# A change to a kernel

A Trainium2 kernel in Tile. Each change is traced through the code before it is run; then its result is given, and at the end why.

## The inputs

From the reference program:

~~~python
kernel_name = 'mk_prb_d2_jaxref_r8_0c3c84'
~~~

The reference program's inputs, by name, type and shape:

~~~text
L0_attn_x: float32 [8, 512, 128]
L0_attn_Q: float32 [64, 128, 16]
L0_attn_K: float32 [64, 128, 16]
L0_attn_V: float32 [64, 128, 16]
L0_attn_W: float32 [128, 64, 16]
L0_ffn_router_weight: float32 [32, 128]
L0_ffn_e_score_bias: float32 [32]
L0_ffn_gate_up_proj: float32 [32, 128, 128]
L0_ffn_down_proj: float32 [32, 128, 64]
L0_ffn_shared_gate_w: float32 [128, 128]
L0_ffn_shared_up_w: float32 [128, 128]
L0_ffn_shared_down_w: float32 [128, 128]
L1_attn_norm_w: float32 [128]
L1_attn_Wq: float32 [128, 128]
L1_attn_Wk: float32 [128, 64]
L1_attn_Wv: float32 [128, 64]
L1_attn_Wo: float32 [128, 128]
L1_attn_gate: float32 []
L1_attn_log_temperature: float32 []
L1_ffn_qweights: int32 [6, 128, 128]
L1_ffn_scales: float32 [6, 128, 8]
L1_ffn_biases: float32 [6, 128]
L1_ffn_lora_a: float32 [6, 32, 128]
L1_ffn_lora_b: float32 [6, 128, 32]
L1_ffn_ln_gamma: float32 [3, 128]
L1_ffn_ln_beta: float32 [3, 128]
~~~

## The kernel

This version passes the check below. Parts that the changes do not touch are left out, as marked.

~~~python
import math
from contextlib import ExitStack, contextmanager
import concourse.bass as bass
import concourse.tile as tile
from concourse import mybir
from concourse._compat import with_exitstack
from concourse.masks import make_causal_mask, make_identity
F32 = mybir.dt.float32
I32 = mybir.dt.int32
U32 = mybir.dt.uint32
AF = mybir.ActivationFunctionType
ALU = mybir.AluOpType
AX = mybir.AxisListType
P = 128
B, L, D = 8, 512, 128
NT = L // P
TT = B * NT
LN_EPS = 1e-5
H0, DK0 = 16, 64
NPAIR = H0 // 2
E, I_E, TOP_K = 32, 64, 6
XW = D + E
NH = 2
TH = TT // NH
NS, GS = 128, 8
NG = NS // GS
SCATTERS = 8
FIRST_SLOTS = 27
assert TH * P * TOP_K + E * (P - 1) < (NS + 1) * P
NEG_PAD = -3.0e38
TAKEN = -3.2e38
H1, KV1, DK1 = 4, 2, 32
RMS_EPS = 1e-6
L2_EPS2 = 1e-24
NBLK, GROUP, RANK = 3, 16, 32
MASKED = -1.0e30
HUGE = 3.0e38
@with_exitstack
def kernel_body(ctx: ExitStack, tc: tile.TileContext, a: dict, out: bass.AP):
    nc = tc.nc
    const = ctx.enter_context(tc.tile_pool(name="const", bufs=1))
    work = ctx.enter_context(tc.tile_pool(name="work", bufs=2))
    small = ctx.enter_context(tc.tile_pool(name="small", bufs=6))
    banks = {}
    @contextmanager
    def psum(**bufs):
        assert sum(bufs.values()) <= 8
        with tc.tile_pool(name="ps", bufs=1, space=bass.MemoryType.PSUM) as pool:
            outer, banks["pool"], banks["bufs"] = dict(banks), pool, bufs
            yield
            banks.clear()
            banks.update(outer)
    def bank(tag, name):
        return banks["pool"].tile([P, 512], F32, tag=tag, name=name, bufs=banks["bufs"][tag])
    def bank_a(name):
        return bank("a", name)
    def bank_b(name):
        return bank("b", name)
    def bank_c(name):
        return bank("c", name)
    x_b, x_in = [], a["x"].rearrange("b (t p) d -> b p t d", p=P)
    for b in range(B):
        t = const.tile([P, NT, D], F32, name=f"x_{b}", tag=f"x_{b}")
        nc.sync.dma_start(out=t, in_=x_in[b])
        x_b.append(t)
    def load(name, shape, src, dtype=F32, pool=const, eng=None):
        t = pool.tile(shape, dtype, name=f"{name}_sb", tag=f"{name}_sb", bufs=1)
        (eng or nc.scalar).dma_start(out=t, in_=src)
        return t
    layer0, layer1, token_rows = ExitStack(), ExitStack(), ExitStack()
    xp = token_rows.enter_context(tc.tile_pool(name="xe", bufs=1, side="right"))
    rows = ctx.enter_context(tc.tile_pool(name="rows", bufs=1, space=bass.MemoryType.DRAM))
    w0 = layer0.enter_context(tc.tile_pool(name="w0", bufs=1))
    wq = load("wq", [P, H0 * DK0], a["Q"], pool=w0)
    wk = load("wk", [P, H0 * DK0], a["K"], pool=w0)
    wv = load("wv", [P, H0 * DK0], a["V"], pool=w0)
    wz = load("wz", [P, NPAIR, D], a["W"].rearrange("(c p) d -> p c d", p=P), pool=w0)
    wr = load("wr", [P, E], a["router"], pool=w0)
    ebias = load("ebias", [P, E], a["ebias"].partition_broadcast(P), pool=w0)
    wsgu = load("wsgu", [P, 2, P], a["shared_gu"], pool=w0)
    wsd = load("wsd", [P, D], a["shared_down"], pool=w0)
    ident = const.tile([P, P], F32, name="ident")
    make_identity(nc, ident)
    mask = const.tile([P, L], F32, name="mask")
    nc.gpsimd.memset(mask, 0.0)
    make_causal_mask(nc, mask[:, L - P :], MASKED)
    neg_half = const.tile([P, 32], F32, name="neg_half")
    nc.gpsimd.memset(neg_half, -0.5)
    ones = w0.tile([P, P], F32, name="ones")
    nc.gpsimd.memset(ones, 1.0)
    earlier = w0.tile([P, P], F32, name="earlier")
# ... lines 92 to 95 left out
    number_i = w0.tile([P, 1], I32, name="number_i")
    nc.gpsimd.iota(number_i, pattern=[[0, 1]], base=0, channel_multiplier=1)
    number = w0.tile([P, 1], F32, name="number")
    nc.vector.tensor_copy(number, number_i)
    def inv_sqrt(dst, src, scale, eps, lower=None):
        n = src.free_size()
        t = small.tile([P, n], F32, name="isq", tag="isq")
        if lower is None:
            nc.vector.tensor_scalar(t, src, scale, eps, ALU.mult, ALU.add)
        else:
            nc.vector.tensor_scalar(t, src, scale, lower, ALU.mult, ALU.max)
        nc.gpsimd.tensor_tensor(dst, t, neg_half[:, :n], ALU.pow)
    def ln_stats(rows):
        n = len(rows)
        mv = small.tile([P, n, 2], F32, name="mv", tag="mv")
        for t, r in enumerate(rows):
            st = small.tile([P, 6], F32, name="bn", tag="bn")
            nc.vector.bn_stats(st, r)
            nc.vector.bn_aggr(mv[:, t, :], st)
        rstd = small.tile([P, n], F32, name="rstd", tag="rstd")
        inv_sqrt(rstd, mv[:, :, 1], 1.0, LN_EPS)
        return mv, rstd
    def normalised(dst, src, mv, rstd, t):
        nc.vector.tensor_scalar(
            dst, src, mv[:, t, 0:1], rstd[:, t : t + 1], ALU.subtract, ALU.mult
        )
    def transposed(dst, src, copy):
        ps = bank_b("tp")
        for t in range(NT):
            nc.tensor.transpose(ps[:, t * P : (t + 1) * P], src[:, t, :], ident)
        copy(dst, ps)
    stage = ExitStack()
    stage.enter_context(psum(b=4))
    tmp = stage.enter_context(tc.tile_pool(name="tmp", bufs=1))
    norm_w = load("norm_w", [P, 1], a["norm_w"], pool=tmp)
    wqkv_in = load("wqkv", [P, 256], a["wqkv"], pool=tmp)
    wo = load("wo", [P, D], a["wo"])
    gate = load("gate", [P, 1], a["gate"].partition_broadcast(P))
    logt = load("logt", [P, 1], a["logt"].partition_broadcast(P), pool=tmp)
    qw = load("qw", [P, 2 * NBLK, D], a["qweights"].rearrange("n o d -> o n d"), I32, pool=tmp)
    qs = load("qs", [P, 2 * NBLK, D // GROUP], a["scales"].rearrange("n o g -> o n g"), pool=tmp)
# ... lines 137 to 139 left out
    bias_col = load("bias_col", [P, 2 * NBLK], a["biases_t"])
    gamma = load("gamma", [P, NBLK], a["gamma"])
    beta = load("beta", [P, NBLK], a["beta"])
    zero = w0.tile([P, 2 * XW], F32, name="zero")
    nc.gpsimd.memset(zero, 0.0)
    xs, ys = [], []
    for h in range(NH):
        xs.append(rows.tile([NS * P, XW], F32, name=f"xs_{h}", tag=f"xs_{h}"))
        ys.append(rows.tile([NS * P, D], F32, name=f"ys_{h}", tag=f"ys_{h}"))
        flat = xs[h].rearrange("(p c r) w -> c p r w", p=P, c=NS // 32)
        for c in range(NS // 32):
            nc.scalar.dma_start(
                out=flat[c].rearrange("p (r two) w -> p r (two w)", two=2),
                in_=zero[:, None, :].to_broadcast([P, 16, 2 * XW]),
            )
    nc.vector.tensor_scalar_mul(wz, wz, 1.0 / H0)
    nc.vector.tensor_scalar_mul(wsd, wsd, 0.5)
    xe = xp.tile([P, TT, XW], F32, name="xe")
    xnT = []
    for b in range(B):
        mv, rstd = ln_stats([x_b[b][:, t, :] for t in range(NT)])
        xn = xe[:, b * NT : (b + 1) * NT, :D]
        for t in range(NT):
            normalised(xn[:, t, :], x_b[b][:, t, :], mv, rstd, t)
        xt = w0.tile([P, L], F32, name=f"xnT_{b}", tag=f"xnT_{b}")
        transposed(xt, xn, nc.scalar.copy)
        xnT.append(xt)
    slot_ids = w0.tile([1, NH * NS], I32, name="slot_ids")
    index = w0.tile([P, TT, TOP_K], U32, name="index")
    with tc.tile_pool(name="route", bufs=1) as rp:
        ex = rp.tile([P, TT, E], F32, name="ex")
        half = TT // 2
        for g in range(2):
            lg = bank_b("lg").rearrange("p (t e) -> p t e", e=E)
            for t in range(half):
                b, tb = divmod(g * half + t, NT)
                nc.tensor.matmul(
                    lg[:, t, :], lhsT=xnT[b][:, tb * P : (tb + 1) * P], rhs=wr,
                    start=True, stop=True,
                )
            mx = rp.tile([P, half], F32, name="mx", tag="mx", bufs=2)
            nc.vector.tensor_reduce(mx, lg, AX.X, ALU.max)
            nc.vector.tensor_tensor(
                ex[:, g * half : (g + 1) * half, :], lg,
# ... lines 184 to 186 left out
        rs = rp.tile([P, TT], F32, name="rs")
        nc.vector.tensor_reduce(rs, ex, AX.X, ALU.add)
        nc.vector.reciprocal(rs, rs)
        rw = rp.tile([P, TT, E], F32, name="rw")
        nc.vector.tensor_tensor(rw, ex, rs[:, :, None].to_broadcast([P, TT, E]), ALU.mult)
        cor = rp.tile([P, TT, E + 2], F32, name="cor")
# ... lines 193 to 196 left out
        top = rp.tile([P, TT, 8], F32, name="top")
        left = rp.tile([P, TT, E + 2], F32, name="left")
        for t in range(TT):
            nc.vector.max(top[:, t, :], cor[:, t, :E])
        nc.gpsimd.memset(top[:, :, TOP_K:], NEG_PAD)
        for t in range(TT):
            nc.vector.match_replace(left[:, t, :], top[:, t, :], cor[:, t, :], TAKEN)
        nc.vector.tensor_tensor(ex, left[:, :, :E], cor[:, :, :E], ALU.not_equal)
        nc.vector.tensor_tensor(rw, rw, ex, ALU.mult)
        ts = rp.tile([P, TT], F32, name="ts")
        nc.vector.tensor_reduce(ts, rw, AX.X, ALU.add)
        nc.vector.tensor_scalar_max(ts, ts, 1e-12)
        nc.vector.reciprocal(ts, ts)
        nc.vector.tensor_tensor(
            xe[:, :, D:], rw, ts[:, :, None].to_broadcast([P, TT, E]), ALU.mult
        )
        sums = ex.rearrange("p (h t) e -> p h t e", h=NH)
        for s in (1, 2, 4, 8):
            longer = rp.tile([P, NH, TH, E], F32, name="sums", tag="sums", bufs=2)
            nc.gpsimd.tensor_copy(longer[:, :, :s], sums[:, :, :s])
            nc.vector.tensor_tensor(
                longer[:, :, s:], sums[:, :, s:], sums[:, :, : TH - s], ALU.add
            )
            sums = longer
        counts = bank_b("counts")[:, : NH * E].rearrange("p (h e) -> p h e", h=NH)
        ranks = []
        for h in range(NH):
            rank = bank_b("rank")
            nc.tensor.matmul(
                rank, lhsT=earlier, rhs=ex[:, h * TH : (h + 1) * TH, :].rearrange("p t e -> p (t e)"),
                start=True, stop=False,
            )
# ... lines 229 to 236 left out
        whole = rp.tile([P, NH, E], I32, name="whole")
        nc.vector.tensor_scalar(whole, counts, float(P - 1), None, ALU.add)
        nc.vector.tensor_scalar(whole, whole, 7, None, ALU.arith_shift_right)
        slots = rp.tile([P, NH, E], F32, name="slots")
        nc.vector.tensor_copy(slots, whole)
        ends = slots
        for s in (1, 2, 4, 8, 16):
            longer = rp.tile([P, NH, E], F32, name="ends", tag="ends", bufs=2)
# ... lines 245 to 249 left out
        base = rp.tile([P, NH, E], F32, name="base")
        nc.vector.tensor_tensor(base, ends, slots, ALU.subtract)
        nc.vector.tensor_scalar(base, base, float(P), 1.0, ALU.mult, ALU.add)
        for h in range(NH):
            nc.vector.tensor_tensor(
                rw[:, h * TH : (h + 1) * TH, :], ranks[h],
                base[:, h, None, :].to_broadcast([P, TH, E]), ALU.add,
            )
        nc.vector.tensor_tensor(rw, rw, ex, ALU.mult)
        for t in range(TT):
            nc.vector.max(top[:, t, :], rw[:, t, :])
        nc.vector.tensor_scalar(index, top[:, :, :TOP_K], -1.0, None, ALU.add)
        before = rp.tile([P, NH, E], F32, name="before")
        nc.vector.tensor_tensor(
            before, number[:, None, :].to_broadcast([P, NH, E]), ends, ALU.is_ge
        )
        owner = rp.tile([P, NH], F32, name="owner")
        nc.vector.tensor_reduce(owner, before, AX.X, ALU.add)
        owner_i = rp.tile([P, NH], I32, name="owner_i")
        nc.vector.tensor_scalar(owner_i, owner, float(E - 1), None, ALU.min)
        owners = rows.tile([NH, NS], I32, name="owners")
        nc.sync.dma_start(out=owners.rearrange("h s -> s h"), in_=owner_i)
        nc.sync.dma_start(out=slot_ids, in_=owners.rearrange("(o h) s -> o (h s)", o=1))
    wqkv = const.tile([P, 256], F32, name="wqkv")
    nc.vector.tensor_scalar_mul(wqkv, wqkv_in, norm_w)
    tscale = const.tile([P, 1], F32, name="tscale")
    nc.scalar.activation(tscale, logt, AF.Exp)
    bias1 = const.tile([P, NBLK, D], F32, name="bias1")
    first_row = const.tile([P, P], F32, name="first_row")
# ... lines 279 to 284 left out
    for n in range(2 * NBLK):
        w = work.tile([P, D // GROUP, GROUP], F32, name="deq", tag="deq", bufs=2)
# ... lines 287 to 296 left out
        wt = const.tile([P, D], F32, name=f"wT_{n}", tag=f"wT_{n}")
# ... lines 298 to 300 left out
    STEPS = ((3,), (2, 0), (1,))
    N0 = B * NPAIR
    load_of = {"dve": 0.0, "act": 0.0}
    def evacuate(dst, src, n, scale=None):
        dve, act = 0.16 + n * 1.04e-3, 0.2 + n * 0.75e-3
        if load_of["dve"] + dve <= load_of["act"] + act:
            load_of["dve"] += dve
            if scale is None:
                nc.vector.tensor_copy(dst, src)
            else:
                nc.vector.tensor_scalar_mul(dst, src, scale)
        else:
            load_of["act"] += act
            if scale is None:
                nc.scalar.copy(dst, src)
            else:
                nc.scalar.mul(dst, src, scale)
    att0 = ExitStack()
    ap = att0.enter_context(tc.tile_pool(name="att0", bufs=2))
    att0.enter_context(psum(s=3, t=2, y=1, m=2))
    qk, vals, probs, pts, ssums, yts, scores = {}, {}, {}, {}, {}, {}, {}
    divided, shared = {}, {}
    def project_qk(n, which):
        b, c = divmod(n, NPAIR)
        ps = bank("m", "qk_ps")
        w = (wq, wk)[which]
        nc.tensor.matmul(
            ps, lhsT=w[:, c * P : (c + 1) * P], rhs=xnT[b], start=True, stop=True
        )
        t = ap.tile([P, L], F32, name="qkT", tag=f"qkT{which}")
        evacuate(t, ps, L, None if which else 1.0 / D)
        qk[n, which] = t
    def project_v(b, g, t):
        if t == 0:
            vals[b, g] = ap.tile([P, NT, 512], F32, name="vs", tag="vs")
        ps = bank("m", "v_ps")
        nc.tensor.matmul(
            ps, lhsT=xnT[b][:, t * P : (t + 1) * P], rhs=wv[:, g * 512 : (g + 1) * 512],
            start=True, stop=True,
        )
        evacuate(vals[b, g][:, t, :], ps, 512)
    def spans(step):
        off = 0
        for i in STEPS[step]:
            yield i, off, (i + 1) * P
            off += (i + 1) * P
    def scores_of(n, step):
        qT, kT = qk[n, 0], qk[n, 1]
        sc = [bank("s", "sc") for _ in range(2)]
        for i, off, w in spans(step):
            for j in range(2):
                r = slice(j * DK0, (j + 1) * DK0)
                nc.tensor.matmul(
                    sc[j][:, off : off + w], lhsT=qT[r, i * P : (i + 1) * P],
                    rhs=kT[r, :w], start=True, stop=True,
                )
        neg = ap.tile([P, 2, L], F32, name="neg", tag="neg")
        nmax = small.tile([P, 4], F32, name="nmax", tag="nmax")
        for k, (i, off, w) in enumerate(spans(step)):
            for j in range(2):
                nc.vector.tensor_tensor_reduce(
                    out=neg[:, j, off : off + w], in0=sc[j][:, off : off + w],
                    in1=mask[:, L - w :], scale=-1.0, scalar=HUGE, op0=ALU.add,
                    op1=ALU.min, accum_out=nmax[:, 2 * k + j : 2 * k + j + 1],
                )
                load_of["dve"] += 0.24 + w * 1.06e-3
        scores[n, step] = neg, nmax
    def exponentials(n, step):
        b, c = divmod(n, NPAIR)
        if (c, step) == (0, 0):
            ssums[b] = ap.tile([P, 2, NPAIR, NT], F32, name="ssum", tag="ssum")
        neg, nmax = scores.pop((n, step))
        pr = ap.tile([P, 2, L], F32, name="pr", tag="pr")
        for k, (i, off, w) in enumerate(spans(step)):
            for j in range(2):
                nc.scalar.activation(
                    pr[:, j, off : off + w], neg[:, j, off : off + w], AF.Exp,
                    bias=nmax[:, 2 * k + j : 2 * k + j + 1], scale=-1.0,
                    accum_out=ssums[b][:, j, c, i : i + 1],
                )
                load_of["act"] += 0.46 + w * 0.86e-3
        probs[n, step] = pr
    def transposes(n, step):
        if step == 0:
            pts[n] = ap.tile([P, 2, 4 * NT, P], F32, name="pT", tag="pT")
        pr, pt = probs.pop((n, step)), pts[n]
        blocks = 2 if step == 2 else 4
        first = STEPS[step][0]
        tp = [bank("t", "pt_ps") for _ in range(1 if step == 2 else 2)]
        for j in range(2):
            ps, at = (tp[0], j * 2) if step == 2 else (tp[j], 0)
            for k in range(blocks):
                nc.tensor.transpose(
                    ps[:, (at + k) * P : (at + k + 1) * P], pr[:, j, k * P : (k + 1) * P],
                    ident,
                )
            if step != 2:
                evacuate(
                    pt[:, j, first :: NT, :], ps.rearrange("p (k q) -> p k q", q=P), 512
                )
        if step == 2:
            evacuate(
                pt[:, :, first : first + 2 * NT : NT, :],
                tp[0].rearrange("p (j k q) -> p j k q", j=2, q=P), 512,
            )
    def values(n):
        b, c = divmod(n, NPAIR)
        pt, vs = pts.pop(n), vals[b, c // 4]
        y = bank("y", "yps")
        for k, lo, hi, i in ((0, 1, 4, 1), (0, 14, 15, 0), (1, 5, 8, 1), (2, 10, 12, 2), (3, 15, 16, 3)):
            for j in range(2):
                h = (2 * c + j) % 8
                nc.tensor.matmul(
                    y[j * DK0 : (j + 1) * DK0, i * P : (i + hi - lo) * P],
                    lhsT=vs[:, k, h * DK0 : (h + 1) * DK0],
                    rhs=pt[:, j, lo:hi, :].rearrange("p s q -> p (s q)"),
                    start=(lo == 1), stop=(k == NT - 1),
                )
        yts[n] = ap.tile([P, L], F32, name="yT", tag="yT", bufs=11)
        evacuate(yts[n], y, L)
    def divisors(b):
        rinv = ap.tile([P, 2 * NPAIR * NT], F32, name="rinv", tag="rinv")
        nc.vector.reciprocal(rinv, ssums.pop(b).rearrange("p j c i -> p (j c i)"))
        ps = bank("m", "rT_ps")
        nc.tensor.transpose(ps[: 2 * NPAIR * NT, :P], rinv, ident)
        rT = ap.tile([2 * NPAIR * NT, P], F32, name="rT", tag="rT", bufs=1)
        nc.vector.tensor_copy(rT, ps[: 2 * NPAIR * NT, :P])
        sums = rows.tile([2, NPAIR, L], F32, name=f"sums_{b}", tag=f"sums_{b}")
        nc.sync.dma_start(
            out=sums.rearrange("j c (i q) -> (j c i) q", q=P), in_=rT
        )
        for c in range(0, NPAIR, 2):
            rb = divided[b, c] = ap.tile([P, 2, L], F32, name="rb", tag="rb")
            for j in range(2):
                nc.sync.dma_start(
                    out=rb[j * DK0 : (j + 1) * DK0],
                    in_=sums[j, c : c + 2].partition_broadcast(DK0),
                )
    def divide(b, c):
        rb = divided.pop((b, c))
        for i in range(2):
            yt = yts[b * NPAIR + c + i]
            nc.vector.tensor_tensor(yt, yt, rb[:, i, :], ALU.mult)
            load_of["dve"] += 0.69
    def shared_expert(b):
        ps = [bank("m", "sgu_ps") for _ in range(2)]
        for k in range(2):
            nc.tensor.matmul(ps[k], lhsT=wsgu[:, k, :], rhs=xnT[b], start=True, stop=True)
        shared[b] = ap.tile([P, L], F32, name="hs", tag="hs", bufs=1)
        gated(shared[b], *ps)
    def gated(dst, g_ps, u_ps):
        th = ap.tile([P, L], F32, name="th", tag="th", bufs=1)
        nc.scalar.activation(th, g_ps, AF.Tanh, scale=0.5)
        nc.vector.scalar_tensor_tensor(th, th, 1.0, g_ps, ALU.add, ALU.mult)
        nc.vector.tensor_tensor(dst, th, u_ps, ALU.mult)
        load_of["act"] += 0.6
        load_of["dve"] += 1.4
    def output(b):
        z = bank("m", "z").rearrange("p (t d) -> p t d", d=D)
        hs = shared.pop(b)
        for t in range(NT):
# ... lines 462 to 468 left out
            )
        for c in range(NPAIR):
            del yts[b * NPAIR + c]
        nc.vector.tensor_tensor(x_b[b], x_b[b], z, ALU.add)
        load_of["dve"] += 0.75
    landed = [nc.alloc_semaphore(f"landed_{k}") for k in range(SCATTERS)]
    rounds = [0]
    def scatter(moves, last):
        with tc.tile_critical(no_gpsimd_drain=True):
            rounds[0] += 1
            for sem, (t, k) in zip(landed, moves, strict=True):
                nc.gpsimd.indirect_dma_start(
                    xs[t // TH], bass.IndirectOffsetOnAxis(index[:, t, k : k + 1], 0),
                    xe[:, t, :], None,
                ).then_inc(sem, 16)
            for sem in landed:
                nc.gpsimd.wait_ge(sem, 16 * rounds[0])
            if last:
                used = range(landed[0].num, landed[-1].num + 1)
                assert len(used) == len(landed)
                nc.gpsimd.dma_reset(used)
                nc.gpsimd.sem_clear(used)
    def expert_slots(h, g):
        at = g * GS * P
        xg = gp.tile([P, GS, D], F32, name="xg", tag="xg")
        nc.sync.dma_start(
            out=xg, in_=xs[h][at : at + GS * P, :D].rearrange("(s p) d -> p s d", p=P)
        )
        wg = gp.tile([P, GS, 2 * I_E], F32, name="wg", tag="wg")
        wd = gp.tile([P, GS // 2, D], F32, name="wd", tag="wd")
        wt = gp.tile([P, GS], F32, name="wt", tag="wt")
        for s in range(GS):
            at_s = h * NS + g * GS + s
            e = nc.sync.value_load(slot_ids[0:1, at_s : at_s + 1], min_val=0, max_val=E - 1)
            nc.sync.dma_start(
                out=wg[:, s, :], in_=a["gate_up"][bass.DynSlice(e, 1)].rearrange("o d f -> d (o f)")
            )
            half = slice((s % 2) * I_E, (s % 2 + 1) * I_E)
            nc.sync.dma_start(
                out=wd[half, s // 2, :],
                in_=a["down"][bass.DynSlice(e, 1)].rearrange("o i d -> i (o d)"),
            )
            nc.sync.dma_start(
                out=wt[:, s : s + 1],
                in_=xs[h][at + s * P : at + (s + 1) * P, bass.DynSlice(e + D, 1)],
            )
        yield
        xt = gp.tile([P, GS, P], F32, name="xt", tag="xt", bufs=1)
        for k in range(2):
            ps = bank("m", "xt_ps")
            for s in range(4):
                nc.tensor.transpose(ps[:, s * P : (s + 1) * P], xg[:, 4 * k + s, :], ident)
            evacuate(xt[:, 4 * k : 4 * k + 4, :].rearrange("p s q -> p (s q)"), ps, L)
            yield
        g_ps, u_ps = bank("m", "g_ps"), bank("m", "u_ps")
        for k, ps in enumerate((g_ps, u_ps)):
            for s in range(GS):
                half = slice((s % 2) * I_E, (s % 2 + 1) * I_E)
                nc.tensor.matmul(
                    ps[half, s // 2 * P : (s // 2 + 1) * P],
                    lhsT=wg[:, s, k * I_E : (k + 1) * I_E], rhs=xt[:, s, :],
                    start=(s < 2), stop=(s >= GS - 2),
                )
        hm = gp.tile([P, L], F32, name="hm", tag="hm")
        gated(hm, g_ps, u_ps)
        yield
        yg = gp.tile([P, GS, D], F32, name="yg", tag="yg", bufs=1)
        y_ps = [bank("m", "ye_ps") for _ in range(2)]
        for s in range(GS):
            half = slice((s % 2) * I_E, (s % 2 + 1) * I_E)
            nc.tensor.matmul(
                y_ps[s % 2][:, s // 2 * P : (s // 2 + 1) * P],
                lhsT=hm[half, s // 2 * P : (s // 2 + 1) * P], rhs=wd[half, s // 2, :],
                start=True, stop=True,
            )
        for j in range(2):
            nc.vector.scalar_tensor_tensor(
                yg[:, j::2, :], y_ps[j].rearrange("p (s d) -> p s d", d=D), 0.5,
                wt[:, j::2, None].to_broadcast([P, GS // 2, D]), ALU.mult, ALU.mult,
            )
            load_of["dve"] += 0.75
        nc.sync.dma_start(
            out=ys[h][at : at + GS * P].rearrange("(s p) d -> p s d", p=P), in_=yg
        )
    def gather(t, k):
        b, tb = divmod(t, NT)
        nc.gpsimd.indirect_dma_start(
            x_b[b][:, tb, :], None, ys[t // TH],
            bass.IndirectOffsetOnAxis(index[:, t, k : k + 1], 0), compute_op=ALU.add,
        )
    experts = ExitStack()
    beside = {}
    def plan(tick, place, job, *args):
        beside.setdefault((tick, place), []).append((job, args))
    def run(tick, place):
        for job, args in beside.pop((tick, place), ()):
            job(*args)
    def other(tick):
        n, k = divmod(tick, 3)
        b, c = divmod(n, NPAIR)
        if k < 2:
            if n + 1 < N0:
                project_qk(n + 1, k)
        elif c < 4:
            project_v(b, 1, c)
        elif b + 1 < B:
            project_v(b + 1, 0, c - 4)
    for b in range(B):
        end = 3 * NPAIR * (b + 1)
        plan(end - 7, 1, shared_expert, b)
        plan(end + 1, 2, divisors, b)
        for c in range(0, NPAIR, 2):
            plan(end + 5 + c // 2, 0, divide, b, c)
        plan(end + 10, 2, output, b)
    moves = [(t, k) for t in range(TT) for k in range(TOP_K)]
    sections = {
        1 + i // SCATTERS: moves[i : i + SCATTERS] for i in range(0, len(moves), SCATTERS)
    }
    for h in range(NH):
        for g in range(NG):
            first = 3 * (FIRST_SLOTS + h * NG + g)
            parts = expert_slots(h, g)
            for tick, place in ((-6, 2), (0, 0), (0, 1), (1, 0), (2, 0)):
                plan(first + tick, place, next, parts, None)
        moves = [
            (t, k) for b in range(h * B // 2, (h + 1) * B // 2) for k in range(TOP_K)
            for t in range(b * NT, (b + 1) * NT)
        ]
        for i, (t, k) in enumerate(moves):
            plan(3 * (FIRST_SLOTS + (h + 1) * NG) + 3 + i // 2, 2, gather, t, k)
    ticks = 3 * N0 + 12
    for n in range(ticks // 3):
        if n in sections:
            scatter(sections.pop(n), not sections)
            if not sections:
                token_rows.close()
                gp = experts.enter_context(tc.tile_pool(name="slots", bufs=2, side="right"))
        with tc.manual_schedule():
            if n == 0:
                for t in range(NT):
# ... lines 609 to 612 left out
            for tick in range(3 * n, 3 * n + 3):
                if tick + 1 < 3 * N0:
                    scores_of(*divmod(tick + 1, 3))
                run(tick, 0)
                if tick < 3 * N0:
                    exponentials(*divmod(tick, 3))
                if 0 < tick <= 3 * N0:
                    transposes(*divmod(tick - 1, 3))
                run(tick, 1)
                if tick < 3 * N0:
                    other(tick)
                if tick >= 4 and (tick - 4) % 3 == 0 and (tick - 4) // 3 < N0:
                    values((tick - 4) // 3)
                run(tick, 2)
    with tc.manual_schedule():
        for tick, place in sorted(beside):
            run(tick, place)
    att0.close()
    layer0.close()
    experts.close()
    xnT1 = [None] * B
    w1 = ctx.enter_context(tc.tile_pool(name="w1", bufs=1, side="right"))
    pp = layer1.enter_context(tc.tile_pool(name="prep1", bufs=1, side="right"))
    heads1, vals1, scores, probs, pts, ssums, yts = {}, {}, {}, {}, {}, {}, {}
    nqk = H1 + KV1
    def transposed1(src, name, pool, bufs=1):
        ps = bank("m", "tp")
        for t in range(NT):
            nc.tensor.transpose(ps[:, t * P : (t + 1) * P], src[:, t, :], ident)
        dst = pool.tile([P, L], F32, name=name, tag=name, bufs=bufs)
        evacuate(dst, ps, L)
        return dst
    def prepared(b):
        mv = small.tile([P, NT, 2], F32, name="mv1", tag="mv1")
        for t in range(NT):
            st = small.tile([P, 6], F32, name="bn", tag="bn")
# ... lines 649 to 651 left out
        rstd = small.tile([P, NT], F32, name="rstd1", tag="rstd1")
        inv_sqrt(rstd, mv[:, :, 1], 1.0, LN_EPS)
        yield
        xn = pp.tile([P, NT, D], F32, name="xn1", tag="xn1", bufs=2)
# ... lines 656 to 661 left out
        ms = small.tile([P, NT], F32, name="ms", tag="ms")
        nc.vector.tensor_tensor(ms, mv[:, :, 1], rstd, ALU.mult)
        nc.vector.tensor_tensor(ms, ms, rstd, ALU.mult)
        rms = small.tile([P, NT], F32, name="rms", tag="rms")
        inv_sqrt(rms, ms, 1.0, RMS_EPS)
        yield
        xt = xnT1[b] = transposed1(xn, f"xnT1_{b}", w1)
        nc.gpsimd.tensor_tensor(x_b[b], x_b[b], xn, ALU.add)
        yield
        qkv = pp.tile([P, NT, 256], F32, name="qkv", tag="qkv", bufs=4)
# ... lines 672 to 685 left out
        sq = pp.tile([P, NT, nqk * DK1], F32, name="sqk", tag="sqk")
# ... lines 687 to 690 left out
        s2 = small.tile([P, NT, nqk], F32, name="s2", tag="s2")
# ... lines 692 to 695 left out
        rn = small.tile([P, NT, nqk], F32, name="rn", tag="rn")
# ... lines 697 to 703 left out
        qn = pp.tile([P, NT, H1, DK1], F32, name="qn", tag="qn")
# ... lines 705 to 707 left out
        kn = pp.tile([P, NT, H1, DK1], F32, name="kn", tag="kn")
# ... lines 709 to 719 left out
    PARTS = 8
    with (
        tc.tile_pool(name="att1", bufs=2) as ap,
        psum(s=4, t=2, m=2),
        tc.manual_schedule(),
    ):
        def scores_of(b, step):
# ... lines 727 to 735 left out
            neg = ap.tile([P, H1, L], F32, name="neg", tag="neg")
            nmax = small.tile([P, 2 * H1], F32, name="nmax", tag="nmax")
# ... lines 738 to 746 left out
        def exponentials(b, step):
            if step == 0:
                ssums[b] = ap.tile([P, NT, H1], F32, name="ssum", tag="ssum")
            neg, nmax = scores.pop((b, step))
            pr = ap.tile([P, H1, L], F32, name="pr", tag="pr")
# ... lines 752 to 760 left out
        def transposes(b, step):
            if step == 0:
                pts[b] = ap.tile([P, H1, 4 * NT, P], F32, name="pT", tag="pT")
            pr, pt = probs.pop((b, step)), pts[b]
            blocks = 2 if step == 2 else 4
            first = STEPS[step][0]
            for h in range(0, H1, 4 // blocks):
                ps = bank("t", "pt_ps")
                for k in range(4):
                    j, kt = divmod(k, blocks)
                    nc.tensor.transpose(
                        ps[:, k * P : (k + 1) * P], pr[:, h + j, kt * P : (kt + 1) * P], ident
                    )
                if step == 2:
                    evacuate(
                        pt[:, h : h + 2, first : first + 2 * NT : NT, :],
                        ps.rearrange("p (j k q) -> p j k q", j=2, q=P), 512,
                    )
                else:
                    evacuate(
                        pt[:, h, first :: NT, :], ps.rearrange("p (k q) -> p k q", q=P), 512
                    )
        def values(b):
            pt, qkv = pts.pop(b), vals1.pop(b)
            rinv = small.tile([P, NT, H1], F32, name="rinv", tag="rinv")
            nc.vector.reciprocal(rinv, ssums.pop(b))
            wide = ap.tile([P, NT, H1, DK1], F32, name="wide", tag="wide", bufs=1)
            nc.gpsimd.tensor_copy(wide, rinv[:, :, :, None].to_broadcast([P, NT, H1, DK1]))
            y = bank("m", "y1_ps")
            for k, lo, hi, i in ((0, 1, 4, 1), (0, 14, 15, 0), (1, 5, 8, 1), (2, 10, 12, 2), (3, 15, 16, 3)):
                for h in range(H1):
                    c0 = (nqk + h * KV1 // H1) * DK1
                    nc.tensor.matmul(
                        y[h * DK1 : (h + 1) * DK1, i * P : (i + hi - lo) * P],
                        lhsT=qkv[:, k, c0 : c0 + DK1],
                        rhs=pt[:, h, lo:hi, :].rearrange("p s q -> p (s q)"),
                        start=(lo == 1), stop=(k == NT - 1),
                    )
            rT = transposed1(wide.rearrange("p t h d -> p t (h d)"), "rT1", ap)
            yT = ap.tile([P, L], F32, name="yT1", tag="yT1")
            nc.vector.tensor_tensor(yT, y, rT, ALU.mult)
            load_of["dve"] += 0.69
            yts[b] = yT
        def output(b):
            yT = yts.pop(b)
            z = bank("m", "z1").rearrange("p (t d) -> p t d", d=D)
            for t in range(NT):
                nc.tensor.matmul(
                    z[:, t, :], lhsT=yT[:, t * P : (t + 1) * P], rhs=wo, start=True, stop=True
                )
            nc.vector.scalar_tensor_tensor(x_b[b], z, gate, x_b[b], ALU.mult, ALU.add)
            load_of["dve"] += 0.75
        slots = {}
# ... lines 814 to 817 left out
        def advance(slot):
            for b in slots.pop(slot, ()):
                next(ahead[b], None)
# ... lines 821 to 823 left out
        for tick in range(3 * B + 3):
# ... lines 825 to 843 left out
    with (
        tc.tile_pool(name="ffn1", bufs=3) as fp,
        psum(y=3, t=3, o=2),
        tc.manual_schedule(),
    ):
        hidden = dict(enumerate(xnT1))
        state = {}
        def linear(n, b):
# ... lines 852 to 863 left out
            nmr = small.tile([P, NT], F32, name="nmr", tag="nmr")
# ... lines 865 to 869 left out
        def norm(n, b):
            yv, mv, rstd, nmr = state[n, b]
            yn = fp.tile([P, NT, D], F32, name="yn", tag="yn")
# ... lines 873 to 883 left out
        def gelu(n, b):
            yn = state[n, b]
            ps = bank("t", "yn_ps")
            for t in range(NT):
                nc.tensor.transpose(ps[:, t * P : (t + 1) * P], yn[:, t, :], ident)
            gT = fp.tile([P, L], F32, name="gT", tag="gT")
            nc.scalar.activation(
                gT, ps, AF.Gelu, bias=beta[:, n : n + 1], scale=gamma[:, n : n + 1]
            )
            load_of["act"] += 0.8
            state[n, b] = gT
        def summed(n, b):
            o_ps = bank("o", "o_ps")
            nc.tensor.matmul(o_ps, lhsT=wT[2 * n + 1], rhs=state.pop((n, b)), start=True, stop=True)
            hN = fp.tile([P, L], F32, name="hN", tag="hN", bufs=B + 2)
            nc.vector.scalar_tensor_tensor(
                hN, o_ps, bias_col[:, 2 * n + 1 : 2 * n + 2], hidden[b], ALU.add, ALU.add
            )
            load_of["dve"] += 0.7
            hidden[b] = hN
        def stored(b):
            ps = bank("t", "fin")
            for t in range(NT):
                nc.tensor.transpose(
                    ps[:, t * P : (t + 1) * P], hidden[b][:, t * P : (t + 1) * P], ident
                )
            o = fp.tile([P, NT, D], F32, name="o", tag="o")
            nc.vector.tensor_tensor(
                o.rearrange("p t d -> p (t d)"), ps, x_b[b].rearrange("p t d -> p (t d)"), ALU.add
            )
            load_of["dve"] += 0.7
            nc.sync.dma_start(out=out_t[b], in_=o)
        items = [(n, b) for n in range(NBLK) for b in range(B)]
        parts = (linear, norm, gelu, summed)
        for tick in range(len(items) + 4):
# ... lines 919 to 923 left out
def kernel(**inputs):
    import numpy as np
    import concourse.bacc as bacc
    from concourse.bass_utils import run_bass_kernel_spmd
    i = {k: np.asarray(v) for k, v in inputs.items()}
    gu = i["L0_ffn_gate_up_proj"].reshape(E, 2, I_E, D)
    laid = {
        "x": i["L0_attn_x"],
        "Q": i["L0_attn_Q"].transpose(1, 2, 0).reshape(D, -1),
        "K": i["L0_attn_K"].transpose(1, 2, 0).reshape(D, -1),
        "V": i["L0_attn_V"].transpose(1, 2, 0).reshape(D, -1),
        "W": i["L0_attn_W"].transpose(2, 1, 0).reshape(-1, D),
        "router": i["L0_ffn_router_weight"].T,
        "ebias": i["L0_ffn_e_score_bias"],
        "gate_up": gu.transpose(0, 3, 1, 2).reshape(E, D, 2 * I_E),
        "down": i["L0_ffn_down_proj"].transpose(0, 2, 1),
        "shared_gu": np.stack([i["L0_ffn_shared_gate_w"].T, i["L0_ffn_shared_up_w"].T], 1),
        "shared_down": i["L0_ffn_shared_down_w"].T,
        "norm_w": i["L1_attn_norm_w"].reshape(D, 1),
        "wqkv": np.concatenate([i["L1_attn_Wq"], i["L1_attn_Wk"], i["L1_attn_Wv"]], 1),
        "wo": i["L1_attn_Wo"],
        "gate": i["L1_attn_gate"].reshape(1),
        "logt": i["L1_attn_log_temperature"].reshape(1),
        "qweights": i["L1_ffn_qweights"],
        "scales": i["L1_ffn_scales"],
# ... lines 949 to 957 left out
    for name, v in laid.items():
        v = np.ascontiguousarray(v)
        arrays[f"in_{name}"] = v
        args[name] = nc.dram_tensor(
            f"in_{name}", v.shape, mybir.dt.from_np(v.dtype), kind="ExternalInput"
        ).ap()
    out = nc.dram_tensor("out_0", (B, L, D), F32, kind="ExternalOutput").ap()
# ... lines 965 to 969 left out
~~~

## The check

Each version is built for the chip and then run in the instruction-level simulator with its race detector on. The run must end, and the outputs must be finite and agree with the reference within bounds. A version can fail by a data race, a semaphore race, a deadlock, NaN or inf, wrong values, a read of memory that it has not written, or a refusal by the build. The simulator fills memory that was never written with NaN and refuses most reads of bytes that still belong to an earlier tile. Tile gives a tile its slot at its first write; tiles of one tag take their slots in the order in which the code first writes them, while other ready work may be reordered; a deadlock over slots is found when the kernel is built.

## Change 1, to the kernel above

~~~diff
--- before.py
+++ after.py
@@ -24,8 +24,8 @@
 TH = TT // NH
 NS, GS = 128, 8
 NG = NS // GS
-SCATTERS = 8
-FIRST_SLOTS = 27
+SCATTERS = 12
+FIRST_SLOTS = (16, 32)
 assert TH * P * TOP_K + E * (P - 1) < (NS + 1) * P
 NEG_PAD = -3.0e38
 TAKEN = -3.2e38
@@ -67,8 +67,12 @@
         t = pool.tile(shape, dtype, name=f"{name}_sb", tag=f"{name}_sb", bufs=1)
         (eng or nc.scalar).dma_start(out=t, in_=src)
         return t
-    layer0, layer1, token_rows = ExitStack(), ExitStack(), ExitStack()
-    xp = token_rows.enter_context(tc.tile_pool(name="xe", bufs=1, side="right"))
+    layer0, layer1 = ExitStack(), ExitStack()
+    token_rows = [ExitStack(), ExitStack()]
+    xps = [
+        s.enter_context(tc.tile_pool(name=f"xe_{h}", bufs=1, side="right"))
+        for s, h in zip(token_rows, reversed(range(NH)))
+    ]
     rows = ctx.enter_context(tc.tile_pool(name="rows", bufs=1, space=bass.MemoryType.DRAM))
     w0 = layer0.enter_context(tc.tile_pool(name="w0", bufs=1))
     wq = load("wq", [P, H0 * DK0], a["Q"], pool=w0)
@@ -140,30 +144,37 @@
     bias_col = load("bias_col", [P, 2 * NBLK], a["biases_t"])
     gamma = load("gamma", [P, NBLK], a["gamma"])
     beta = load("beta", [P, NBLK], a["beta"])
-    zero = w0.tile([P, 2 * XW], F32, name="zero")
+    zero = w0.tile([P, XW], F32, name="zero")
     nc.gpsimd.memset(zero, 0.0)
     xs, ys = [], []
     for h in range(NH):
         xs.append(rows.tile([NS * P, XW], F32, name=f"xs_{h}", tag=f"xs_{h}"))
         ys.append(rows.tile([NS * P, D], F32, name=f"ys_{h}", tag=f"ys_{h}"))
-        flat = xs[h].rearrange("(p c r) w -> c p r w", p=P, c=NS // 32)
-        for c in range(NS // 32):
-            nc.scalar.dma_start(
-                out=flat[c].rearrange("p (r two) w -> p r (two w)", two=2),
-                in_=zero[:, None, :].to_broadcast([P, 16, 2 * XW]),
-            )
+    def clear(h, parts):
+        v = xs[h].rearrange("(c p r) w -> c p r w", p=P, r=16)
+        for c in parts:
+            nc.sync.dma_start(
+                out=v[c], in_=zero[:, None, :].to_broadcast([P, 16, XW])
+            )
+    for h in range(NH):
+        clear(h, range(NS // 16))
     nc.vector.tensor_scalar_mul(wz, wz, 1.0 / H0)
     nc.vector.tensor_scalar_mul(wsd, wsd, 0.5)
-    xe = xp.tile([P, TT, XW], F32, name="xe")
+    xe = [
+        xp.tile([P, TH, XW], F32, name=f"xe_{h}", tag=f"xe_{h}")
+        for h, xp in enumerate(reversed(xps))
+    ]
     xnT = []
     for b in range(B):
         mv, rstd = ln_stats([x_b[b][:, t, :] for t in range(NT)])
-        xn = xe[:, b * NT : (b + 1) * NT, :D]
+        h, t0 = divmod(b * NT, TH)
+        xn = xe[h][:, t0 : t0 + NT, :D]
         for t in range(NT):
             normalised(xn[:, t, :], x_b[b][:, t, :], mv, rstd, t)
         xt = w0.tile([P, L], F32, name=f"xnT_{b}", tag=f"xnT_{b}")
         transposed(xt, xn, nc.scalar.copy)
         xnT.append(xt)
+    slot_rows = rows.tile([NH, NS, E], F32, name="slot_rows")
     slot_ids = w0.tile([1, NH * NS], I32, name="slot_ids")
     index = w0.tile([P, TT, TOP_K], U32, name="index")
     with tc.tile_pool(name="route", bufs=1) as rp:
@@ -207,9 +218,11 @@
         nc.vector.tensor_reduce(ts, rw, AX.X, ALU.add)
         nc.vector.tensor_scalar_max(ts, ts, 1e-12)
         nc.vector.reciprocal(ts, ts)
-        nc.vector.tensor_tensor(
-            xe[:, :, D:], rw, ts[:, :, None].to_broadcast([P, TT, E]), ALU.mult
-        )
+        for h in range(NH):
+            ht = slice(h * TH, (h + 1) * TH)
+            nc.vector.tensor_tensor(
+                xe[h][:, :, D:], rw[:, ht, :], ts[:, ht, None].to_broadcast([P, TH, E]), ALU.mult
+            )
         sums = ex.rearrange("p (h t) e -> p h t e", h=NH)
         for s in (1, 2, 4, 8):
             longer = rp.tile([P, NH, TH, E], F32, name="sums", tag="sums", bufs=2)
@@ -267,6 +280,14 @@
         nc.vector.tensor_reduce(owner, before, AX.X, ALU.add)
         owner_i = rp.tile([P, NH], I32, name="owner_i")
         nc.vector.tensor_scalar(owner_i, owner, float(E - 1), None, ALU.min)
+        chosen = rp.tile([P, NH, E], F32, name="chosen")
+        nc.vector.tensor_scalar(
+            chosen[:, :, :1], before[:, :, :1], -1.0, 1.0, ALU.mult, ALU.add
+        )
+        nc.vector.tensor_tensor(
+            chosen[:, :, 1:], before[:, :, : E - 1], before[:, :, 1:], ALU.subtract
+        )
+        nc.sync.dma_start(out=slot_rows.rearrange("h s e -> s h e"), in_=chosen)
         owners = rows.tile([NH, NS], I32, name="owners")
         nc.sync.dma_start(out=owners.rearrange("h s -> s h"), in_=owner_i)
         nc.sync.dma_start(out=slot_ids, in_=owners.rearrange("(o h) s -> o (h s)", o=1))
@@ -354,7 +375,7 @@
                     sc[j][:, off : off + w], lhsT=qT[r, i * P : (i + 1) * P],
                     rhs=kT[r, :w], start=True, stop=True,
                 )
-        neg = ap.tile([P, 2, L], F32, name="neg", tag="neg")
+        neg = ap.tile([P, 2, L], F32, name="neg", tag="neg", bufs=3)
         nmax = small.tile([P, 4], F32, name="nmax", tag="nmax")
         for k, (i, off, w) in enumerate(spans(step)):
             for j in range(2):
@@ -370,16 +391,15 @@
         if (c, step) == (0, 0):
             ssums[b] = ap.tile([P, 2, NPAIR, NT], F32, name="ssum", tag="ssum")
         neg, nmax = scores.pop((n, step))
-        pr = ap.tile([P, 2, L], F32, name="pr", tag="pr")
         for k, (i, off, w) in enumerate(spans(step)):
             for j in range(2):
                 nc.scalar.activation(
-                    pr[:, j, off : off + w], neg[:, j, off : off + w], AF.Exp,
+                    neg[:, j, off : off + w], neg[:, j, off : off + w], AF.Exp,
                     bias=nmax[:, 2 * k + j : 2 * k + j + 1], scale=-1.0,
                     accum_out=ssums[b][:, j, c, i : i + 1],
                 )
                 load_of["act"] += 0.46 + w * 0.86e-3
-        probs[n, step] = pr
+        probs[n, step] = neg
     def transposes(n, step):
         if step == 0:
             pts[n] = ap.tile([P, 2, 4 * NT, P], F32, name="pT", tag="pT")
@@ -425,23 +445,21 @@
         nc.tensor.transpose(ps[: 2 * NPAIR * NT, :P], rinv, ident)
         rT = ap.tile([2 * NPAIR * NT, P], F32, name="rT", tag="rT", bufs=1)
         nc.vector.tensor_copy(rT, ps[: 2 * NPAIR * NT, :P])
-        sums = rows.tile([2, NPAIR, L], F32, name=f"sums_{b}", tag=f"sums_{b}")
-        nc.sync.dma_start(
+        sums = divided[b] = rows.tile([2, NPAIR, L], F32, name=f"sums_{b}", tag=f"sums_{b}")
+        nc.scalar.dma_start(
             out=sums.rearrange("j c (i q) -> (j c i) q", q=P), in_=rT
         )
-        for c in range(0, NPAIR, 2):
-            rb = divided[b, c] = ap.tile([P, 2, L], F32, name="rb", tag="rb")
-            for j in range(2):
-                nc.sync.dma_start(
-                    out=rb[j * DK0 : (j + 1) * DK0],
-                    in_=sums[j, c : c + 2].partition_broadcast(DK0),
-                )
+    def spread(b, c):
+        rb = divided[b, c] = ap.tile([P, L], F32, name="rb", tag="rb")
+        for j in range(2):
+            nc.scalar.dma_start(
+                out=rb[j * DK0 : (j + 1) * DK0],
+                in_=divided[b][j, c].partition_broadcast(DK0),
+            )
     def divide(b, c):
-        rb = divided.pop((b, c))
-        for i in range(2):
-            yt = yts[b * NPAIR + c + i]
-            nc.vector.tensor_tensor(yt, yt, rb[:, i, :], ALU.mult)
-            load_of["dve"] += 0.69
+        yt = yts[b * NPAIR + c]
+        nc.vector.tensor_tensor(yt, yt, divided.pop((b, c)), ALU.mult)
+        load_of["dve"] += 0.69
     def shared_expert(b):
         ps = [bank("m", "sgu_ps") for _ in range(2)]
         for k in range(2):
@@ -479,7 +497,7 @@
             for sem, (t, k) in zip(landed, moves, strict=True):
                 nc.gpsimd.indirect_dma_start(
                     xs[t // TH], bass.IndirectOffsetOnAxis(index[:, t, k : k + 1], 0),
-                    xe[:, t, :], None,
+                    xe[t // TH][:, t % TH, :], None,
                 ).then_inc(sem, 16)
             for sem in landed:
                 nc.gpsimd.wait_ge(sem, 16 * rounds[0])
@@ -489,44 +507,53 @@
                 nc.gpsimd.dma_reset(used)
                 nc.gpsimd.sem_clear(used)
     def expert_slots(h, g):
-        at = g * GS * P
-        xg = gp.tile([P, GS, D], F32, name="xg", tag="xg")
+        at, four = g * GS * P, GS // 2
+        xg, wx = [], []
+        oh = gp.tile([P, GS, E], F32, name="oh", tag="oh")
         nc.sync.dma_start(
-            out=xg, in_=xs[h][at : at + GS * P, :D].rearrange("(s p) d -> p s d", p=P)
-        )
-        wg = gp.tile([P, GS, 2 * I_E], F32, name="wg", tag="wg")
-        wd = gp.tile([P, GS // 2, D], F32, name="wd", tag="wd")
-        wt = gp.tile([P, GS], F32, name="wt", tag="wt")
-        for s in range(GS):
-            at_s = h * NS + g * GS + s
-            e = nc.sync.value_load(slot_ids[0:1, at_s : at_s + 1], min_val=0, max_val=E - 1)
+            out=oh.rearrange("p s e -> p (s e)"),
+            in_=slot_rows[h, g * GS : (g + 1) * GS]
+            .rearrange("s e -> (s e)").partition_broadcast(P),
+        )
+        for k in range(2):
+            t = gp.tile([P, four, XW], F32, name="xg", tag="xg")
             nc.sync.dma_start(
-                out=wg[:, s, :], in_=a["gate_up"][bass.DynSlice(e, 1)].rearrange("o d f -> d (o f)")
-            )
-            half = slice((s % 2) * I_E, (s % 2 + 1) * I_E)
-            nc.sync.dma_start(
-                out=wd[half, s // 2, :],
-                in_=a["down"][bass.DynSlice(e, 1)].rearrange("o i d -> i (o d)"),
-            )
-            nc.sync.dma_start(
-                out=wt[:, s : s + 1],
-                in_=xs[h][at + s * P : at + (s + 1) * P, bass.DynSlice(e + D, 1)],
-            )
-        yield
+                out=t,
+                in_=xs[h][at + k * four * P : at + (k + 1) * four * P].rearrange(
+                    "(s p) w -> p s w", p=P
+                ),
+            )
+            xg.append(t)
+        for k in range(2):
+            t = gp.tile([P, four, 2 * I_E + D], F32, name="wx", tag="wx", bufs=3)
+            for s in range(four):
+                at_s = h * NS + g * GS + k * four + s
+                e = nc.sync.value_load(slot_ids[0:1, at_s : at_s + 1], min_val=0, max_val=E - 1)
+                nc.sync.dma_start(
+                    out=t[:, s, :],
+                    in_=a["experts"][bass.DynSlice(e, 1)].rearrange("o d f -> d (o f)"),
+                )
+            wx.append(t)
+            yield
         xt = gp.tile([P, GS, P], F32, name="xt", tag="xt", bufs=1)
         for k in range(2):
             ps = bank("m", "xt_ps")
-            for s in range(4):
-                nc.tensor.transpose(ps[:, s * P : (s + 1) * P], xg[:, 4 * k + s, :], ident)
-            evacuate(xt[:, 4 * k : 4 * k + 4, :].rearrange("p s q -> p (s q)"), ps, L)
-            yield
+            for s in range(four):
+                nc.tensor.transpose(ps[:, s * P : (s + 1) * P], xg[k][:, s, :D], ident)
+            evacuate(xt[:, four * k : four * (k + 1), :].rearrange("p s q -> p (s q)"), ps, L)
+            mine = oh[:, four * k : four * (k + 1), :]
+            nc.vector.tensor_tensor(mine, mine, xg[k][:, :, D:], ALU.mult)
+        wt = gp.tile([P, GS], F32, name="wt", tag="wt")
+        nc.vector.tensor_reduce(wt, oh, AX.X, ALU.add)
+        load_of["dve"] += 0.95
+        yield
         g_ps, u_ps = bank("m", "g_ps"), bank("m", "u_ps")
         for k, ps in enumerate((g_ps, u_ps)):
             for s in range(GS):
                 half = slice((s % 2) * I_E, (s % 2 + 1) * I_E)
                 nc.tensor.matmul(
                     ps[half, s // 2 * P : (s // 2 + 1) * P],
-                    lhsT=wg[:, s, k * I_E : (k + 1) * I_E], rhs=xt[:, s, :],
+                    lhsT=wx[s // four][:, s % four, k * I_E : (k + 1) * I_E], rhs=xt[:, s, :],
                     start=(s < 2), stop=(s >= GS - 2),
                 )
         hm = gp.tile([P, L], F32, name="hm", tag="hm")
@@ -538,7 +565,8 @@
             half = slice((s % 2) * I_E, (s % 2 + 1) * I_E)
             nc.tensor.matmul(
                 y_ps[s % 2][:, s // 2 * P : (s // 2 + 1) * P],
-                lhsT=hm[half, s // 2 * P : (s // 2 + 1) * P], rhs=wd[half, s // 2, :],
+                lhsT=hm[half, s // 2 * P : (s // 2 + 1) * P],
+                rhs=wx[s // four][half, s % four, 2 * I_E :],
                 start=True, stop=True,
             )
         for j in range(2):
@@ -576,33 +604,31 @@
     for b in range(B):
         end = 3 * NPAIR * (b + 1)
         plan(end - 7, 1, shared_expert, b)
-        plan(end + 1, 2, divisors, b)
-        for c in range(0, NPAIR, 2):
-            plan(end + 5 + c // 2, 0, divide, b, c)
-        plan(end + 10, 2, output, b)
+        plan(end + 1, 3, divisors, b)
+        for c in range(NPAIR):
+            plan(end + 3 + c, 1, spread, b, c)
+            plan(end + 4 + c, 1, divide, b, c)
+        plan(end + 12, 3, output, b)
     moves = [(t, k) for t in range(TT) for k in range(TOP_K)]
-    sections = {
-        1 + i // SCATTERS: moves[i : i + SCATTERS] for i in range(0, len(moves), SCATTERS)
-    }
+    sections = [moves[i : i + SCATTERS] for i in range(0, len(moves), SCATTERS)]
     for h in range(NH):
         for g in range(NG):
-            first = 3 * (FIRST_SLOTS + h * NG + g)
+            first = 3 * (FIRST_SLOTS[h] + g)
             parts = expert_slots(h, g)
-            for tick, place in ((-6, 2), (0, 0), (0, 1), (1, 0), (2, 0)):
+            for tick, place in ((-2, 3), (-1, 1), (0, 1), (1, 2), (2, 0)):
                 plan(first + tick, place, next, parts, None)
         moves = [
             (t, k) for b in range(h * B // 2, (h + 1) * B // 2) for k in range(TOP_K)
             for t in range(b * NT, (b + 1) * NT)
         ]
         for i, (t, k) in enumerate(moves):
-            plan(3 * (FIRST_SLOTS + (h + 1) * NG) + 3 + i // 2, 2, gather, t, k)
-    ticks = 3 * N0 + 12
-    for n in range(ticks // 3):
-        if n in sections:
-            scatter(sections.pop(n), not sections)
-            if not sections:
-                token_rows.close()
-                gp = experts.enter_context(tc.tile_pool(name="slots", bufs=2, side="right"))
+            plan(3 * (FIRST_SLOTS[h] + NG) + 3 + i // 2, 3, gather, t, k)
+    for n in range(N0 + 5):
+        if 0 < n <= len(sections):
+            scatter(sections[n - 1], n == len(sections))
+        if n == 13:
+            token_rows[1].close()
+            gp = experts.enter_context(tc.tile_pool(name="slots", bufs=2, side="right"))
         with tc.manual_schedule():
             if n == 0:
                 for t in range(NT):
@@ -624,12 +650,14 @@
                 if tick >= 4 and (tick - 4) % 3 == 0 and (tick - 4) // 3 < N0:
                     values((tick - 4) // 3)
                 run(tick, 2)
+                run(tick, 3)
     with tc.manual_schedule():
         for tick, place in sorted(beside):
             run(tick, place)
     att0.close()
     layer0.close()
     experts.close()
+    token_rows[0].close()
     xnT1 = [None] * B
     w1 = ctx.enter_context(tc.tile_pool(name="w1", bufs=1, side="right"))
     pp = layer1.enter_context(tc.tile_pool(name="prep1", bufs=1, side="right"))
@@ -935,8 +963,13 @@
         "W": i["L0_attn_W"].transpose(2, 1, 0).reshape(-1, D),
         "router": i["L0_ffn_router_weight"].T,
         "ebias": i["L0_ffn_e_score_bias"],
-        "gate_up": gu.transpose(0, 3, 1, 2).reshape(E, D, 2 * I_E),
-        "down": i["L0_ffn_down_proj"].transpose(0, 2, 1),
+        "experts": np.concatenate(
+            [
+                gu.transpose(0, 3, 1, 2).reshape(E, D, 2 * I_E),
+                np.tile(i["L0_ffn_down_proj"].transpose(0, 2, 1), (1, 2, 1)),
+            ],
+            2,
+        ),
         "shared_gu": np.stack([i["L0_ffn_shared_gate_w"].T, i["L0_ffn_shared_up_w"].T], 1),
         "shared_down": i["L0_ffn_shared_down_w"].T,
         "norm_w": i["L1_attn_norm_w"].reshape(D, 1),
~~~

### Trace

1. The hunks in order.
 - Constants: `SCATTERS = 12`, `FIRST_SLOTS = (16, 32)`.
 - Two right-side pools `xe_1`, `xe_0` replace `xe`.
 - `zero` becomes [P, 160]; `clear` writes `xs` in 8 chunks per half on the sync queue.
 - `xe` becomes a list of two [P, 16, 160] tiles; `slot_rows` is a new DRAM tile.
 - The routing weights are written per half; `chosen` is new and is stored to `slot_rows`.
 - `neg` gets bufs=3 and `pr` goes; the exponential works in place.
 - `divisors` is split from `spread`; `rb` is [P, L]; these DMAs move to the scalar queue.
 - The scatter source is indexed by half.
 - `expert_slots` is rewritten with tags `oh`, `xg`, `wx` (bufs 3) and `wt`.
 - The plan has a place 3 and new ticks; the pool swap is at n == 13; `token_rows[0]` closes late.
 - The host side concatenates `experts`.

2. Do the pools close last-in first-out, and does each tile sit in its own pool? The zip pairs `token_rows[0]` with h=1 and `token_rows[1]` with h=0, so `xps` is [xe_1, xe_0] and `reversed(xps)` gives h=0 the pool `xe_0`. At n=13 `token_rows[1]` closes the top pool, `xe_0`. Then `slots` opens above `xe_1`; at the end `experts.close()` comes before `token_rows[0].close()`. The order holds.

3. Is `xe_0` still read at n=13? There are 32·6 = 192 moves, so 16 sections of 12, run at n=1..16. Section 1 is t=0,1; section 8 (n=8) ends with t=15; section 9 starts with t=16. All reads of `xe_0` are issued by n=8, with waits on every semaphore inside the section. `xe_1` is read through n=16 and its pool stays open.

4. Semaphores: `zip(..., strict=True)` meets 12 and 12. Each round adds 16 to each, and the wait is `16 * rounds[0]`, which is 16 at first, 128 at n=8 and 256 last. One DMA per semaphore is in flight, so no partial count of another DMA can fill it. The Trainium skill's DMA page says the full 16 means all data landed. Clear follows only after the last wait, at n=16. The rows within a section are distinct slots of distinct (token, expert) pairs.

5. Does `clear` cover everything? 16384 rows = c·128·16, so c=8, and `range(NS // 16)` is 0..7. Each destination chunk is [128, 16, 160], matching the broadcast `zero`. The indirect writes name the whole tile `xs[...]`, so Tile has an access to order after the clears. Every padding row reads as zero.

6. Is `chosen` the one-hot of the owner? `before[s,h,e]` is 1 where s >= ends[e], and ends is non-decreasing. Column 0 is 1 - before0; column e is before[e-1] - before[e]. With owner 5, before is 1 for e=0..4, so only column 5 is 1. A slot past the end gives all zeros, hence weight 0, and no index points there. The three slices write all 32 columns. `slot_rows` is written whole before any group's read of `slot_rows[h, g*8:(g+1)*8]`, a tracked DRAM tile; 256 values are broadcast to `oh` [P, 256].

7. The weight: `mine` multiplies 4·32 one-hot columns by `xg[k][:, :, D:]`, and the reduce gives [P, 8]. That picks the column the old `DynSlice(e + D, 1)` read. Both operands are fp32 SBUF at partition 0. The dtype and shapes agree.

8. Experts on the host: gate_up is (32, 128, 128); down transposed is (32, 64, 128), tiled to (32, 128, 128); concatenated it is (32, 128, 256). The load fills `t[:, s, :]` of width 128+128. For s=5: `half` is 64..127, `wx[1][64:128, 1, 128:]` holds the second copy of down for that expert, and `hm[half]` starts at 64 too. Closed by `np.tile(..., (1, 2, 1))`.

9. Generator count: yields at k=0, k=1, after `wt`, after `gated`, then the end, so five calls match five places. Group with first=48: loads at (46,3) and (47,1), transposes at (48,1), gate/up at (49,2), down at (50,0). The next group has first=51: (49,3) and (50,1).

10. Could `wx` with 3 slots deadlock? At (49,3) slots 0 and 1 are live and slot 2 is taken. At (50,1) slot 0 is needed; its last reader is at (50,0), earlier in code. `xg` takes its two slots at (49,3), after the reads at (48,1). `oh` and `wt` have two each. `xt` is rewritten at (51,1), after its read at (49,2). The last h=0 group has first=93; h=1 starts at 96, the same spacing, and its last group has first=141. No cycle.

11. Are rows scattered before being read? `xs[0]` completes at n=8 and its first read is at tick 46, n=15. `xs[1]` completes at n=16 and its first read is at tick 94. Gathers of half 0 start at tick 3·32+3 = 99, after the last store at 95; half 1 starts at 147, after 143. Updates of `x_b` by `gather` and `output` are ordinary tracked writes and their sum does not depend on order.

12. In-place `neg`: at tick 10, `scores_of` writes tile 11, tile 10 is exponentiated and tile 9 transposed; that is 3 live. Tile 8 was transposed at tick 9. Input and output patterns are identical element by element. The bank and mask lines of `scores_of` in layer 0 are unchanged. Step 2 reads only 256 columns, which were written.

13. Division: for b=0, end=24. `divisors` runs at (25,3), after `values(7)` at 25; `spread(0,0)` at (27,1), `divide(0,0)` at (28,1), then `spread(0,1)`. `rb` needs at most two slots. `divided[b]` and `divided[b, c]` are separate keys. The last divide is at 35, and `output` at (36,3). `yT` has 11 slots: by tick 36 `values(10)` has run (tick 34), giving n=0..10 live; `values(11)` is at 37. Exactly 11. For b=7 output is at 204, and the loop reaches tick 206. `hs` is freed at end+12 and rewritten at end+17.

14. PSUM: s=3, t=2, y=1, m=2 is unchanged, and each place 3 job takes `m` banks and evacuates within its call. `g_ps` and `u_ps` are both consumed by `gated` before the next request.

15. Space, per partition, with `slots` open.
 - `slots`: oh 2048, xg 5120, wx 12288, xt 4096, wt 64, hm 4096, yg 4096 = 31808; with `xe_1` 10240 the right side is 42048. Before it was 32832.
 - att0: qkT 8192, vs 16384, neg 12288, ssum 512, pT 32768, yT 22528, rinv 512, rT 512, rb 4096, hs 2048, th 2048 = 101888.
 - w0: weights 16384, wr/ebias 256, wsgu 1024, wsd 512, ones/earlier 1024, numbers 64, zero 640, xnT 16384, slot_ids 1024, index 768 = 38080.
 - const: 25888; `small` about 3840; printed `work` 1024.
 
 The sum is 212768 against about 212,800, so almost nothing is spare. The old version sums to 212384, so the growth is 384 bytes. Omitted `work` tiles in the dequantising lines could decide it; no printed line exceeds the limit.

16. No printed line yields a race, cycle, wrong value or unwritten read. The one real exposure is the space total, which barely fits as counted, thanks to the smaller `zero`, `rb` and merged `neg`. The riskiest new access is the `slots` pool over `xe_0` while `xe_1` is still scattered; the waits `wait_ge(sem, 16 * rounds[0])` by n=8 and the separate pools close it. The forecast is a pass.

Verdict before the run: it passes the check (chance of passing: 79 in 100).

### Result

The version passed the check. It also gave the right result on a Trainium2 chip.

## Why change 1 passed

A near version produced NaN or inf:

~~~text
NonfiniteError: xs_0_162 has 5856 nan elements, 7.1484375%
~~~

From that version to this one:

~~~diff
--- before.py
+++ after.py
@@ -145,5 +145,5 @@
     gamma = load("gamma", [P, NBLK], a["gamma"])
     beta = load("beta", [P, NBLK], a["beta"])
-    zero = w0.tile([P, D], F32, name="zero")
+    zero = w0.tile([P, XW], F32, name="zero")
     nc.gpsimd.memset(zero, 0.0)
     xs, ys = [], []
@@ -155,5 +155,5 @@
         for c in parts:
             nc.sync.dma_start(
-                out=v[c, :, :, :D], in_=zero[:, None, :].to_broadcast([P, 16, D])
+                out=v[c], in_=zero[:, None, :].to_broadcast([P, 16, XW])
             )
     for h in range(NH):
~~~

Each group now loads whole rows of `xs`. `t = gp.tile([P, four, XW], ...)` takes all 160 columns, and `nc.vector.tensor_tensor(mine, mine, xg[k][:, :, D:], ALU.mult)` uses the last 32. The scatter writes only the rows that `index` names. Padding rows get their bytes from `clear` alone, whose `out=v[c], in_=zero[:, None, :].to_broadcast([P, 16, XW])` covers the full width and all 16384 rows of a half.

The near version cleared `v[c, :, :, :D]` from a `zero` of width `D`, so columns 128 to 159 of padding rows were never written. Its message counts 5856 NaN elements at 7.1484375%, hence 81920 elements in all. That is 128·4·160, the size of one `xg` load. 5856 is 183·32, which fits 183 padding rows with 32 unwritten weight columns each. The message names `xs_0_162`, so the faulty bytes are in `xs[0]`; that the read is an `xg` load is likely, from the count.

A zero in `oh` would not remove a NaN in the product. The rule, that unwritten memory holds NaN, comes from the check. No printed gather index points at padding rows, so harm on a chip from the near version is doubtful and not run.

The trace in hindsight. The forecast was right. Step 5 decided it: the clear covers 8·128·16 = 16384 rows at width 160. Step 6 adds that slots past the end have an all-zero one-hot. Its "three slices write all 32 columns" is a miscount: two writes, to `chosen[:, :, :1]` and `chosen[:, :, 1:]`, cover them.

Step 14 is false where it says "each place 3 job takes `m` banks": the first part of `expert_slots` and `gather` also run at place 3 and take none.

Step 15 recounts to 212768 of about 212,800 bytes, almost nothing spare, but rests on left-out lines of the `work` pool; the successful build settles that doubt. Step 16 names the `slots` pool over `xe_0` as riskiest, while the near version broke at the clear. The wx, yT and scatter counts of steps 4, 10 and 13 recount correctly.

To carry over. When a change widens a load from a scattered DRAM buffer to whole rows, check that the initial clear covers every column of the rows the scatter leaves out; multiplying by a zero mask does not excuse unwritten columns.
